# A change to a kernel

A Trainium2 kernel in Tile for eight cores. Each change is traced through the code before it is run; then its result is given, and at the end why.

## The inputs

From the reference program:

~~~python
kernel_name = 'mk_cond_resid_d2_seqx_r2_c85c95'
~~~

The reference program's inputs, by name, type and shape, before any split over the cores:

~~~text
x: bfloat16 [8, 512, 512]
cond_1024: bfloat16 [8, 512]
L0_cond_base_layer: bfloat16 [512, 512]
L0_cond_w1: bfloat16 [512, 512]
L0_cond_b1: bfloat16 [512]
L0_cond_w2: bfloat16 [512, 8192]
L0_cond_b2: bfloat16 [8192]
L0_cond_ln_g: bfloat16 [512]
L0_cond_ln_b: bfloat16 [512]
L1_cond_router_W: bfloat16 [1024, 8]
L1_cond_router_bias: bfloat16 [8]
L1_cond_w1: bfloat16 [512, 1024]
L1_cond_w3: bfloat16 [512, 1024]
L1_cond_w2: bfloat16 [1024, 512]
L1_cond_W1e: bfloat16 [8, 512, 512]
L1_cond_W2e: bfloat16 [8, 512, 512]
~~~

## The kernel

This version passes the check below.

~~~python
import concourse.bass as bass
from concourse import mybir
from concourse.libnrt import PhysicalAddress, get_dma_mask_from_physical, logical_to_physical_core_id
from concourse.masks import make_identity
from concourse.kernels.custom_comms.mesh import tile_mesh_einops_device
BF = mybir.dt.bfloat16
F32 = mybir.dt.float32
I32 = mybir.dt.int32
ACT = mybir.ActivationFunctionType
ALU = mybir.AluOpType
AX = mybir.AxisListType
ET = mybir.EngineType
ALL = ("core_a", "core_b", "hbm")
GROUPS = [list(range(8))]
P = 128
C = 512
NE = 8
SYNC = mybir.DependencyInfo(mybir.DependencyClass.Sync, mybir.DependencyReason.DATA)
NOSYNC = mybir.DependencyInfo(mybir.DependencyClass.NoSync, mybir.DependencyReason.DATA)
def input_shard_spec():
    return {
        "x": (ALL, None, None),
        "L0_cond_w2": (None, ALL),
        "L0_cond_b2": (ALL,),
    }
def kernel(tc, ins, outs):
    from contextlib import ExitStack
    with ExitStack() as st:
        body(tc, ins, outs[0], st)
def body(tc, ins, out, st):
    from contextlib import ExitStack
    nc = tc.nc
    psum = bass.MemoryType.PSUM
    wp = st.enter_context(tc.tile_pool(name="w", bufs=1))
    kp = st.enter_context(tc.tile_pool(name="k", bufs=1))
    sp = st.enter_context(tc.tile_pool(name="s", bufs=2))
    psO = st.enter_context(tc.tile_pool(name="psO", bufs=2, space=psum))
    psT = st.enter_context(tc.tile_pool(name="psT", bufs=2, space=psum))
    psM = st.enter_context(tc.tile_pool(name="psM", bufs=1, space=psum))
    MM = [psM.tile([P, C], F32, name=f"mm{i}") for i in range(4)]
    early = ExitStack()
    ep = early.enter_context(tc.tile_pool(name="early", bufs=1))
    pid = nc.vector.partition_id()
    ordered = ExitStack()
    ordered.enter_context(tc.manual_schedule(engines={ET.PE, ET.DVE, ET.Activation, ET.SP}))
    cond = ep.tile([8, C], BF, name="cond")
    nc.sync.dma_start(cond[:], ins["cond_1024"][:, :])
    lng = ep.tile([P, 4], BF, name="lng")
    lnb = ep.tile([P, 4], BF, name="lnb")
    b1 = ep.tile([P, 4], BF, name="b1")
    b2 = ep.tile([P, 2, 4], BF, name="b2")
    rW = wp.tile([P, 8, NE], BF, name="rW")
    rb = kp.tile([P, NE], BF, name="rb")
    nc.scalar.dma_start(lng[:], ins["L0_cond_ln_g"][:].rearrange("(p k) -> p k", k=4))
    nc.scalar.dma_start(lnb[:], ins["L0_cond_ln_b"][:].rearrange("(p k) -> p k", k=4))
    nc.scalar.dma_start(b1[:], ins["L0_cond_b1"][:].rearrange("(p k) -> p k", k=4))
    nc.scalar.dma_start(b2[:], ins["L0_cond_b2"][:].rearrange("(n p t) -> p n t", n=2, t=4))
    x_tok = ep.tile([P, 4, C], BF, name="x_tok")
    nc.sync.dma_start(x_tok[:], ins["x"][0].rearrange("(a p) c -> p a c", p=P))
    w1c = ep.tile([P, 4, C], BF, name="w1c")
    nc.sync.dma_start(w1c[:], ins["L0_cond_w1"][:, :].rearrange("(p k) i -> p k i", k=4))
    w2c = [ep.tile([P, 4, C], BF, name=f"w2c{n}") for n in range(2)]
    for n in range(2):
        nc.sync.dma_start(w2c[n][:], ins["L0_cond_w2"][:, n * C : (n + 1) * C].rearrange("(p k) i -> p k i", k=4))
    base = [ep.tile([P, 2, C], BF, name=f"base{n}") for n in range(2)]
    nc.scalar.dma_start(rb[:], ins["L1_cond_router_bias"][:].partition_broadcast(P))
    for n in range(2):
        nc.sync.dma_start(base[n][:], ins["L0_cond_base_layer"][n * 256 : (n + 1) * 256, :].rearrange("(a p) c -> p a c", p=P))
    w1 = wp.tile([P, 2, 4, C], BF, name="w1")
    w3 = wp.tile([P, 2, 4, C], BF, name="w3")
    w2 = wp.tile([P, 8, C], BF, name="w2")
    W1e = [wp.tile([P, 2, 4, C], BF, name=f"W1e{i}") for i in range(4)]
    W2e = [wp.tile([P, 4, C], BF, name=f"W2e{e}") for e in range(NE)]
    def load_up(t, name, n):
        return nc.sync.dma_start(t[:, n], ins[name][:, n * C : (n + 1) * C].rearrange("(a p) e -> p a e", p=P))
    load_up(w1, "L1_cond_w1", 0)
    ident = kp.tile([P, P], BF, name="ident")
    make_identity(nc, ident[:])
    ones = kp.tile([P, P], BF, name="ones")
    nc.gpsimd.memset(ones[:], 1.0)
    mhalf = kp.tile([8, 1], F32, name="mhalf")
    nc.gpsimd.memset(mhalf[:], -0.5)
    tab = [kp.tile([8, 1], F32, name=f"tab{i}") for i in range(3)]
    nc.scalar.activation(tab[0][:], mhalf[:], ACT.Gelu)
    tri = kp.tile([P, P], BF, name="tri")
    nc.gpsimd.affine_select(out=tri[:], in_=ones[:], compare_op=ALU.is_gt, fill=0.0, base=0,
                            pattern=[[1, P]], channel_multiplier=-1)
    iow = kp.tile([P, NE], F32, name="iow")
    for e in range(NE):
        nc.gpsimd.memset(iow[:, e : e + 1], float(NE - e))
    ioti = ep.tile([P, C], I32, name="ioti")
    nc.gpsimd.iota(ioti[:], pattern=[[1, C]], base=-256, channel_multiplier=0)
    iot = kp.tile([P, C], BF, name="iot")
    nc.gpsimd.tensor_copy(iot[:], ioti[:])
    wz = kp.tile([P, C], BF, name="wz")
    nc.vector.memset(wz[:], 0.0)
    st6 = kp.tile([8, 6], F32, name="st6")
    nc.vector.bn_stats(st6[:], cond[:])
    mv = kp.tile([8, 2], F32, name="mv")
    nc.vector.bn_aggr(mv[:], st6[:])
    rstd = kp.tile([8, 1], F32, name="rstd")
    vareps = kp.tile([8, 1], F32, name="vareps")
    nc.vector.tensor_scalar(vareps[:], mv[:, 1:2], 1e-5, None, op0=ALU.add)
    nc.gpsimd.tensor_tensor(rstd[:], vareps[:], mhalf[:], op=ALU.pow)
    b1f = kp.tile([P, 4], F32, name="b1f")
    nc.gpsimd.tensor_copy(b1f[:], b1[:])
    ident2 = kp.tile([P, P], BF, name="ident2")
    nc.vector.tensor_scalar(ident2[:], ident[:], 2.0, None, op0=ALU.mult)
    ln = ep.tile([8, C], BF, name="ln")
    nc.vector.tensor_scalar(ln[:], cond[:], mv[:, 0:1], rstd[:], op0=ALU.subtract, op1=ALU.mult)
    scrap = psO.tile([P, C], F32, name="scrap", tag="o")
    def keep_warm(n):
        for _ in range(n):
            nc.tensor.matmul(scrap[:], lhsT=wz[:, 0:P], rhs=wz[:], start=True, stop=True)
    keep_warm(9)
    pt = psT.tile([P, 4, 8], BF, name="pt", tag="t")
    for k in range(4):
        nc.tensor.transpose(pt[:, k, :], ln[:, k::4], ident[0:8, 0:8])
    aeg = kp.tile([P, 4, 8], F32, name="aeg")
    aeT = kp.tile([P, 4, 8], BF, name="aeT")
    nc.vector.tensor_tensor(aeg[:], pt[:], lng[:].unsqueeze(2).to_broadcast([P, 4, 8]), op=ALU.mult)
    nc.vector.tensor_tensor(aeT[:], aeg[:], lnb[:].unsqueeze(2).to_broadcast([P, 4, 8]), op=ALU.add)
    ptc = psO.tile([P, 4, 8], BF, name="ptc", tag="o")
    for k in range(4):
        nc.tensor.transpose(ptc[:, k, :], cond[:, k * P : (k + 1) * P], ident[0:8, 0:8])
    xT = ep.tile([P, 4, C], BF, name="xT")
    for k in range(4):
        ptx = psT.tile([P, C], BF, name="ptx", tag="t")
        for a in range(4):
            nc.tensor.transpose(ptx[:, a * P : (a + 1) * P], x_tok[:, a, k * P : (k + 1) * P], ident[:])
        if k % 2:
            nc.scalar.copy(xT[:, k, :], ptx[:])
        else:
            nc.vector.tensor_copy(xT[:, k, :], ptx[:])
    condT = kp.tile([P, 4, 8], BF, name="condT")
    nc.vector.tensor_copy(condT[:], ptc[:])
    condB = kp.tile([P, 4, P], BF, name="condB")
    nc.vector.tensor_copy(condB[:], condT[:, :, bass.ds(pid, 1)].to_broadcast([P, 4, P]))
    keep_warm(2)
    ph = psT.tile([P, 4, 8], F32, name="ph", tag="t")
    for i in range(4):
        for k in range(4):
            nc.tensor.matmul(ph[:, i, :], lhsT=w1c[:, k, i::4], rhs=aeT[:, k, :], start=k == 0, stop=k == 3)
    hT = kp.tile([P, 4, 8], BF, name="hT")
    for i in range(4):
        nc.scalar.activation(hT[:, i, :], ph[:, i, :], ACT.Gelu, bias=b1f[:, i : i + 1])
    nc.scalar.activation(tab[1][:], mhalf[:], ACT.Sigmoid)
    mine = ep.tile([8, 1024], BF, name="mine")
    keep_warm(2)
    px1 = [MM[j][:] for j in range(4)]
    def base_rows(k, js=range(4)):
        for j in js:
            nc.tensor.matmul(px1[j], lhsT=base[k // 2][:, k % 2, j * P : (j + 1) * P], rhs=xT[:, k, :], start=k == 0, stop=False)
    mine = ep.tile([8, 1024], BF, name="mine")
    for n in range(2):
        px = psT.tile([P, 4, 8], F32, name="px", tag="t")
        for t in range(4):
            for i in range(4):
                nc.tensor.matmul(px[:, t, :], lhsT=w2c[n][:, i, t::4], rhs=hT[:, i, :], start=i == 0, stop=i == 3)
        xb = kp.tile([P, 4, 8], BF, name=f"xb{n}")
        if n:
            for k in range(2):
                blk = base[0][:, k, k * P : (k + 1) * P]
                nc.vector.tensor_tensor(blk, blk, ident2[:], op=ALU.add)
        nc.vector.tensor_tensor(xb[:], px[:], b2[:, n, :].unsqueeze(2).to_broadcast([P, 4, 8]), op=ALU.add)
        if n:
            base_rows(0, (0, 1))
        else:
            keep_warm(2)
        pxt = psT.tile([8, 4, P], BF, name="pxt", tag="t")
        for t in range(4):
            nc.tensor.transpose(pxt[:, t, :], xb[:, t, :], ident[:])
        release = nc.scalar.copy(mine[:, n * C : (n + 1) * C].rearrange("b (p t) -> b t p", t=4), pxt[:])
    for k in range(2, 4):
        blk = base[1][:, k % 2, k * P : (k + 1) * P]
        nc.vector.tensor_tensor(blk, blk, ident2[:], op=ALU.add)
    xw = ep.tile([8, 1024], BF, name="xw")
    tile_mesh_einops_device(tc, xw[:], mine[:], rearrange="R S c -> S R c", replica_groups=GROUPS)
    base_rows(0, (2, 3))
    base_rows(1)
    base_rows(2)
    held = load_up(w3, "L1_cond_w3", 0)
    tc.add_manual_dep(held.ins, release.ins.name, SYNC, reason="behind the L0 exchange")
    nc.sync.dma_start(rW[:], ins["L1_cond_router_W"][:, :].rearrange("(a p) e -> p a e", p=P))
    load_up(w1, "L1_cond_w1", 1)
    load_up(w3, "L1_cond_w3", 1)
    for e in range(NE):
        nc.sync.dma_start(W1e[e // 2][:, e % 2], ins["L1_cond_W1e"][e].rearrange("(a p) h -> p a h", p=P))
        if e == 3:
            nc.sync.dma_start(w2[:], ins["L1_cond_w2"][:, :].rearrange("(a p) e -> p a e", p=P))
    for e in range(NE):
        nc.sync.dma_start(W2e[e][:], ins["L1_cond_W2e"][e].rearrange("(a p) h -> p a h", p=P))
    pab = psT.tile([P, 8, 8], BF, name="pab", tag="t")
    for r in range(8):
        nc.tensor.transpose(pab[:, r, :], xw[:, r::8], ident[0:8, 0:8])
    ab = kp.tile([P, 8, 8], BF, name="ab")
    nc.vector.tensor_copy(ab[:], pab[:].rearrange("p r s -> p s r"))
    base_rows(3)
    pbT = psT.tile([8, 4, P], BF, name="pbT", tag="t")
    for s in range(4):
        nc.tensor.transpose(pbT[:, s, :], ab[:, 4 + s, :], ident[:])
    bT = kp.tile([8, 4, P], BF, name="bT")
    nc.vector.tensor_copy(bT[:], pbT[:])
    uT = kp.tile([8, C], BF, name="uT")
    for n, eng in ((0, nc.scalar.copy), (1, nc.vector.tensor_copy)):
        pu = psT.tile([8, 256], F32, name="pu", tag="t")
        cols = slice(n * 256, (n + 1) * 256)
        for s in range(4):
            nc.tensor.matmul(pu[:], lhsT=ab[:, s, :], rhs=xT[:, s, cols], start=s == 0, stop=s == 3)
        eng(uT[:, cols], pu[:])
    pl = psT.tile([P, 4, NE], F32, name="pl", tag="t")
    for a in range(4):
        for k in range(4):
            nc.tensor.matmul(pl[:, a, :], lhsT=condB[:, k, :], rhs=rW[:, 4 + k, :], start=a == 0 and k == 0, stop=False)
    keep_warm(1)
    x1T = kp.tile([P, 4, C], BF, name="x1T")
    for j in range(4):
        nc.tensor.matmul(px1[j], lhsT=bT[:, j, :], rhs=uT[:], start=False, stop=True)
    keep_warm(1)
    for j in range(4):
        if j % 2:
            nc.scalar.copy(x1T[:, j, :], px1[j])
        else:
            nc.vector.tensor_copy(x1T[:, j, :], px1[j])
    for k in range(4):
        for a in range(4):
            nc.tensor.matmul(pl[:, a, :], lhsT=x1T[:, k, a * P : (a + 1) * P], rhs=rW[:, k, :], start=False, stop=a == 3 and k == 3)
    sg = kp.tile([P, 4, NE], F32, name="sg")
    nc.scalar.activation(sg[:], pl[:], ACT.Sigmoid)
    g = kp.tile([P, 8, C], BF, name="g")
    def shared_up(j, between=None, after_all=None):
        n, c = divmod(j, 4)
        pA, pB = MM[2 * (j % 2)], MM[2 * (j % 2) + 1]
        for k in range(4):
            nc.tensor.matmul(pA[:], lhsT=w1[:, n, k, c * P : (c + 1) * P], rhs=x1T[:, k, :], start=k == 0, stop=k == 3)
        sA = sp.tile([P, C], BF, name="sA")
        nc.scalar.activation(sA[:], pA[:], ACT.Silu)
        if between:
            between()
        for k in range(4):
            nc.tensor.matmul(pB[:], lhsT=w3[:, n, k, c * P : (c + 1) * P], rhs=x1T[:, k, :], start=k == 0, stop=k == 3)
        if j < 4:
            sB = sp.tile([P, C], BF, name="sB")
            nc.scalar.copy(sB[:], pB[:])
            nc.gpsimd.tensor_tensor(g[:, j, :], sA[:], sB[:], op=ALU.mult)
        else:
            nc.vector.tensor_tensor(g[:, j, :], sA[:], pB[:], op=ALU.mult)
        if after_all:
            after_all()
    x1 = kp.tile([P, 4, C], BF, name="x1")
    def x1_rows(a):
        ptx = psT.tile([P, C], BF, name="ptx1", tag="t")
        for k in range(4):
            nc.tensor.transpose(ptx[:, k * P : (k + 1) * P], x1T[:, k, a * P : (a + 1) * P], ident[:])
        nc.scalar.copy(x1[:, a, :], ptx[:])
    bc = lambda ap: ap.unsqueeze(2).to_broadcast([P, 4, NE])
    rb4 = rb[:].unsqueeze(1).to_broadcast([P, 4, NE])
    iow4 = iow[:].unsqueeze(1).to_broadcast([P, 4, NE])
    sel = kp.tile([P, 4, NE], F32, name="sel")
    nc.vector.tensor_tensor(sel[:], sg[:], rb4, op=ALU.add)
    mk2 = kp.tile([P, 2, 4, NE], F32, name="mk2")
    mcat = kp.tile([P, 4, 2, NE], BF, name="mcat")
    lt = kp.tile([P, 2, 4, NE], F32, name="lt")
    sv = [kp.tile([P, 4], F32, name=f"v{i}") for i in range(2)]
    sgm = [kp.tile([P, 4, NE], F32, name=f"sgm{i}") for i in range(2)]
    for i in range(2):
        m = kp.tile([P, 4], F32, name=f"m{i}")
        nc.vector.tensor_reduce(m[:], sel[:], axis=AX.X, op=ALU.max)
        eq = kp.tile([P, 4, NE], F32, name=f"eq{i}")
        nc.vector.tensor_tensor(eq[:], sel[:], bc(m[:]), op=ALU.is_equal)
        nc.vector.tensor_tensor(eq[:], eq[:], iow4, op=ALU.mult)
        nc.vector.tensor_reduce(m[:], eq[:], axis=AX.X, op=ALU.max)
        nc.vector.tensor_tensor(mk2[:, i], eq[:], bc(m[:]), op=ALU.is_equal)
        if i == 0:
            nc.vector.scalar_tensor_tensor(sel[:], mk2[:, 0], -1e30, sel[:], op0=ALU.mult, op1=ALU.add)
        nc.vector.tensor_tensor(lt[:, i], iow4, bc(m[:]), op=ALU.is_lt)
    nc.vector.tensor_tensor(mcat[:, :, 0, :], mk2[:, 0], mk2[:, 1], op=ALU.add)
    nc.vector.tensor_tensor(mcat[:, :, 1, :], lt[:, 0], lt[:, 1], op=ALU.add)
    shared_up(0)
    x1_rows(0)
    x1_rows(1)
    shared_up(1)
    x1_rows(2)
    x1_rows(3)
    slots = []
    def positions():
        pp = psT.tile([P, 4, NE], F32, name="pp", tag="t")
        pc = psT.tile([1, 5, NE], F32, name="pc", tag="t")
        slots.extend((pp, pc))
        for h in range(2):
            for a in (2 * h, 2 * h + 1):
                nc.tensor.matmul(pp[:, a, :], lhsT=tri[:], rhs=mcat[:, a, 0, :], start=True, stop=False)
                if a % 2:
                    nc.tensor.matmul(pp[:, a, :], lhsT=ones[:], rhs=mcat[:, a - 1, 0, :], start=False, stop=False)
                nc.tensor.matmul(pp[:, a, :], lhsT=ones[:], rhs=mcat[:, 2 * h, 1, :], start=False, stop=False)
                nc.tensor.matmul(pp[:, a, :], lhsT=ones[:], rhs=mcat[:, 2 * h + 1, 1, :], start=False, stop=True)
        for h in range(2):
            nc.tensor.matmul(pc[:, 2 * h : 2 * h + 2], lhsT=ones[:, 0:1], rhs=mcat[:, 2 * h], start=True, stop=False)
            nc.tensor.matmul(pc[:, 2 * h : 2 * h + 2], lhsT=ones[:, 0:1], rhs=mcat[:, 2 * h + 1], start=False, stop=True)
        for a in range(4):
            nc.tensor.matmul(pc[:, 4], lhsT=ones[:, 0:1], rhs=mcat[:, a, 0], start=a == 0, stop=a == 3)
    shared_up(2, positions)
    pp, pc = slots
    for i in range(2):
        nc.vector.tensor_tensor(sgm[i][:], mk2[:, i], sg[:], op=ALU.mult)
        nc.vector.tensor_reduce(sv[i][:], sgm[i][:], axis=AX.X, op=ALU.add)
    den = kp.tile([P, 4], F32, name="den")
    ok = kp.tile([P, 4], F32, name="ok")
    rec = kp.tile([P, 4], F32, name="rec")
    nc.vector.tensor_tensor(den[:], sv[0][:], sv[1][:], op=ALU.add)
    nc.vector.tensor_scalar(ok[:], den[:], 1e-9, None, op0=ALU.is_gt)
    nc.vector.tensor_scalar(den[:], den[:], 1e-9, None, op0=ALU.add)
    nc.vector.reciprocal(rec[:], den[:])
    gs = [kp.tile([P, 4], F32, name=f"g{i}") for i in range(2)]
    for i in range(2):
        nc.vector.tensor_tensor(gs[i][:], sv[i][:], rec[:], op=ALU.mult)
        nc.vector.scalar_tensor_tensor(gs[i][:], gs[i][:], -0.5, ok[:], op0=ALU.add, op1=ALU.mult)
        nc.vector.tensor_scalar(gs[i][:], gs[i][:], 0.5, None, op0=ALU.add)
    row = kp.tile([1, 4, NE], I32, name="row")
    nc.vector.tensor_scalar(row[:, 0], pc[:, 4], 1.0, None, op0=ALU.max)
    nc.vector.tensor_copy(row[:, 1:3], pc[:, 1:4:2])
    nc.vector.tensor_copy(row[:, 3], pc[:, 0])
    sm = kp.tile([P, 2, 4, NE], F32, name="sm")
    for i in range(2):
        nc.vector.scalar_tensor_tensor(sm[:, i], pp[:], -256.0, mk2[:, i], op0=ALU.add, op1=ALU.mult)
    slot = kp.tile([P, 2, 4], F32, name="slot")
    nc.vector.tensor_reduce(slot[:], sm[:], axis=AX.X, op=ALU.add)
    Pall = kp.tile([P, 4, C], BF, name="Pall")
    Pm, Pg = [Pall[:, a, :] for a in range(4)], []
    for a in range(4):
        u = [sp.tile([P, C], BF, name=f"u{i}") for i in range(2)]
        for i in range(2):
            nc.vector.tensor_scalar(u[i][:], iot[:], slot[:, i, a : a + 1], gs[i][:, a : a + 1],
                                    op0=ALU.is_equal, op1=ALU.mult)
        pg = kp.tile([P, C], BF, name=f"Pg{a}")
        nc.vector.tensor_tensor(pg[:], u[0][:], u[1][:], op=ALU.add)
        nc.vector.tensor_scalar(Pm[a], pg[:], 0.0, None, op0=ALU.is_gt)
        Pg.append(pg)
    early.close()
    lp = st.enter_context(tc.tile_pool(name="late", bufs=1, reuse_waits="tile"))
    why = "counts and exclusive prefix sums of 256 tokens' two choices by construction"
    flat = row[:].rearrange("p b e -> p (b e)")
    def registers(i, n, engines, lo, hi):
        return nc.values_load_multi_w_load_instructions(
            flat[:, i * NE : (i + n) * NE], engines=engines, min_val=lo, max_val=hi,
            skip_runtime_bounds_check_because=why)[1]
    cnt = registers(0, 1, (ET.PE, ET.Activation), 1, 512)
    bas0 = registers(1, 1, (ET.DVE, ET.Activation), 0, 512)
    bas1 = registers(2, 1, (ET.DVE, ET.Activation), 0, 512)
    cnt0 = registers(3, 1, (ET.DVE, ET.Activation), 0, 256)
    msp, msa = {}, {}
    def set_shape(e):
        msp[e] = nc.tensor.move_shape([nc.tensor.shape_register(e)], [[(1, cnt[e])]])
        msa[e] = nc.scalar.move_shape([nc.scalar.shape_register(e)], [[(1, cnt[e])]])
    def after(inst, ms):
        tc.add_manual_dep(inst.ins, ms.ins.name, NOSYNC, reason="reads the shape register")
    xg = [lp.tile([P, 4, 768], BF, name=f"xg{h}") for h in range(2)]
    for h in range(2):
        nc.gpsimd.memset(xg[h][:, :, 512:768], 0.0)
    def dispatch(h, k):
        pt2 = psT.tile([P, C], F32, name="pgat", tag="t")
        for a in (2 * h, 2 * h + 1):
            nc.tensor.matmul(pt2[:], lhsT=x1[:, a, k * P : (k + 1) * P], rhs=Pm[a], start=a % 2 == 0, stop=a % 2 == 1)
        if k % 2:
            nc.scalar.copy(xg[h][:, k, 0:512], pt2[:])
        else:
            nc.vector.tensor_copy(xg[h][:, k, 0:512], pt2[:])
    xe = {}
    def fetch0(e):
        xe[e] = sp.tile([P, 4, C], BF, name="xe", bufs=3)
        nc.vector.tensor_copy(xe[e][:, :, 0:256], xg[0][:, :, bass.ds(bas0[e], 256)])
    def fetch1(e):
        nc.vector.tensor_copy(xe[e][:, :, bass.ds(cnt0[e], 256)], xg[1][:, :, bass.ds(bas1[e], 256)])
    step = lambda h, k: (lambda: dispatch(h, k))
    shared_up(3)
    shared_up(4, step(0, 0), step(0, 1))
    shared_up(5, step(0, 2), step(0, 3))
    set_shape(0)
    set_shape(1)
    shared_up(6, step(1, 0), step(1, 1))
    set_shape(2)
    set_shape(3)
    def last_dispatch():
        dispatch(1, 2)
        dispatch(1, 3)
        for e in range(3):
            fetch0(e)
        fetch1(0)
    shared_up(7, last_dispatch)
    nc.scalar.activation(tab[2][:], mhalf[:], ACT.Gelu)
    fetch1(1)
    fetch1(2)
    he = [w1[:, 0], w1[:, 1], w3[:, 0], w3[:, 1]] + [lp.tile([P, 4, C], BF, name=f"he{e}")[:] for e in range(4, NE)]
    yT = [lp.tile([P, 4, 768], BF, name=f"yT{h}") for h in range(2)]
    GT = [kp.tile([P, 4, 2, P], BF, name=f"GT{h}") for h in range(2)]
    y = [x1T, Pall]
    o = [kp.tile([P, 2 if i < 2 else 1, 256], BF, name=f"o{i}") for i in range(6)]
    po = {}
    def bank(c, a):
        if (c, a) not in po:
            if c == 1 and a >= 2:
                po[c, a] = MM[a - 2][:, 0:256]
            elif c == 1:
                po[c, a] = psO.tile([P, 256], F32, name="po", tag="o")[:]
            else:
                t = psO.tile([P, 2, 256], F32, name="po", tag="o")
                po[c, a], po[c, a + 1] = t[:, 0, :], t[:, 1, :]
                po[c, a // 2, "both"] = t[:]
        return po[c, a]
    def mm1(e, jp):
        rp, ra = nc.tensor.shape_register(e), nc.scalar.shape_register(e)
        for j in (2 * jp, 2 * jp + 1):
            for k in range(4):
                after(nc.tensor.matmul(MM[j][:].shape_from_register(rp), lhsT=W1e[e // 2][:, e % 2, k, j * P : (j + 1) * P],
                                       rhs=xe[e][:, k, :].shape_from_register(rp), start=k == 0, stop=k == 3), msp[e])
            after(nc.scalar.activation(he[e][:, j, :].shape_from_register(ra),
                                       MM[j][:].shape_from_register(ra), ACT.Gelu), msa[e])
    def mm2(e, c):
        rp = nc.tensor.shape_register(e)
        for cc, eng in ((0, nc.scalar.copy), (1, nc.vector.tensor_copy)):
            ct = 2 * c + cc
            ps = MM[2 * (e % 2) + cc]
            for j in range(4):
                after(nc.tensor.matmul(ps[:].shape_from_register(rp), lhsT=W2e[e][:, j, ct * P : (ct + 1) * P],
                                       rhs=he[e][:, j, :].shape_from_register(rp), start=j == 0, stop=j == 3), msp[e])
            eng(yT[0][:, ct, bass.ds(bas0[e], 256)], ps[:, 0:256])
            eng(yT[1][:, ct, bass.ds(bas1[e], 256)], ps[:, bass.ds(cnt0[e], 256)])
    def down(c, units):
        for u in units:
            a, j = divmod(u, 8)
            nc.tensor.matmul(bank(c, a), lhsT=g[:, j, a * P : (a + 1) * P], rhs=w2[:, j, c * 256 : (c + 1) * 256],
                             start=j == 0 and (a % 2 == 0 or c == 1), stop=False)
    def gate_rows(h):
        pgt = psT.tile([P, 4, 2, P], BF, name="pgt", tag="t")
        for i in range(4):
            for a in range(2):
                nc.tensor.transpose(pgt[:, i, a, :], Pg[2 * h + a][:, i * P : (i + 1) * P], ident[:])
        nc.scalar.copy(GT[h][:], pgt[:])
    def y_rows(h, c, part):
        cols = slice(c * 256, (c + 1) * 256)
        pty = psT.tile([P, 2, 256], BF, name="pty", tag="t")
        for i in range(2):
            for cc in range(2):
                at = (2 * part + i) * P
                nc.tensor.transpose(pty[:, i, cc * P : (cc + 1) * P], yT[h][:, 2 * c + cc, at : at + P], ident[:])
        eng = nc.scalar.copy if part else nc.vector.tensor_copy
        eng(y[h][:, 2 * part : 2 * part + 2, cols], pty[:])
    def combine(c, tiles):
        cols = slice(c * 256, (c + 1) * 256)
        h = tiles[0] // 2
        for i in range(4):
            for a in tiles:
                nc.tensor.matmul(bank(c, a), lhsT=GT[h][:, i, a % 2, :], rhs=y[h][:, i, cols],
                                 start=False, stop=a == tiles[-1] and i == 3)
        if len(tiles) == 2:
            to, acc, rows = o[h][:], po[c, h, "both"], x1[:, 2 * h : 2 * h + 2, cols]
        else:
            to, acc, rows = o[2 + tiles[0]][:, 0, :], bank(c, tiles[0]), x1[:, tiles[0], cols]
        nc.vector.scalar_tensor_tensor(to, acc, 1.0 / 3.0, rows, op0=ALU.mult, op1=ALU.add)
    unit = iter(range(32))
    take = lambda n: [next(unit) for _ in range(n)]
    for e in range(NE):
        mm1(e, 0)
        down(0, take(1))
        if e in (0, 3):
            gate_rows(e // 3)
        if e + 4 < NE:
            set_shape(e + 4)
        down(0, take(1))
        mm1(e, 1)
        if e + 3 < NE:
            fetch0(e + 3)
            fetch1(e + 3)
    for e in range(NE):
        mm2(e, 0)
        down(0, take(2))
    unit = iter(range(32))
    for e in range(NE):
        mm2(e, 1)
        if e < 2:
            y_rows(e, 0, 0)
            y_rows(e, 0, 1)
        elif e < 4:
            combine(0, (0, 1) if e == 2 else (2, 3))
        elif e < 7:
            down(1, take(3))
    down(1, take(6))
    y_rows(0, 1, 0)
    y_rows(0, 1, 1)
    down(1, take(1))
    combine(1, (0,))
    combine(1, (1,))
    down(1, take(4))
    y_rows(1, 1, 0)
    y_rows(1, 1, 1)
    down(1, take(4))
    combine(1, (2,))
    down(1, take(8))
    combine(1, (3,))
    ordered.close()
    recv = [W1e[i][:].rearrange("p n k (r c) -> p (n k r) c", c=C) for i in range(4)]
    pieces = [(0, 2, 0, recv[0]), (2, 2, 0, recv[1])]
    pieces += [(a, 1, 256, recv[2 + a // 2][:, :, a % 2 * 256 : a % 2 * 256 + 256]) for a in range(4)]
    with tc.collective(replica_groups=GROUPS, shared_outs=recv, sems=6) as tcc:
        for arm in tc.SwitchCoreId([ET.Pool, ET.SP], n=256):
            rank = arm.logical % 8
            first = arm.logical - rank
            phys = lambda r: logical_to_physical_core_id(first + r, arm.node_id_4, trn_type="TRN2")
            dst = phys(0)
            if rank:
                pa = PhysicalAddress.from_phys(dst, node_id=arm.node_id_4)
                mask = get_dma_mask_from_physical(arm.pa.phys, dst)
                for i, (_, _, _, to) in enumerate(pieces):
                    tcc.remote_dma(to[:, rank, :], o[i][:].rearrange("p a c -> p (a c)"), remote_sem=tcc.sems[i],
                                   pid=pa.pnc, routing_id=pa.rid, dma_engine_mask=mask)
            else:
                tcc.wait_entry_barrier(synchronizes=recv)
                total = sum(get_dma_mask_from_physical(phys(r), dst).bit_count() for r in range(1, 8))
                def own(i):
                    t, n, c, _ = pieces[i]
                    nc.sync.dma_start(out[0, t * P : (t + n) * P, c : c + 256].rearrange("(a p) c -> p a c", p=P), o[i][:])
                for i, (t, n, c, at) in enumerate(pieces):
                    if i in (0, 2):
                        own(i)
                        own(i + 1)
                    elif i >= 4:
                        own(i)
                    tcc.wait_inc(tcc.sems[i], total, acquire=[at])
                    for a in range(n):
                        nc.sync.dma_start(
                            out[1:8, (t + a) * P : (t + a + 1) * P, c : c + 256].rearrange("r p c -> p r c"),
                            at[:, 1:8, a * 256 : (a + 1) * 256])
~~~

## The check

Each version is built for the chip and then run in the instruction-level simulator with its race detector on. The run must end, and the outputs must be finite and agree with the reference within bounds. A version can fail by a data race, a semaphore race, a deadlock, NaN or inf, wrong values, a read of memory that it has not written, or a refusal by the build. The simulator fills memory that was never written with NaN and refuses most reads of bytes that still belong to an earlier tile. Tile gives a tile its slot at its first write; tiles of one tag take their slots in the order in which the code first writes them, while other ready work may be reordered; a deadlock over slots is found when the kernel is built. The race detector takes semaphore waits and drains, with what follows from them, as order. Queue order serves between TensorE's matmuls and transposes, except in the row-tile case below; on another engine it does not order a compute instruction's write after an earlier compute instruction's read, whatever the distance. It also counts as data races, when nothing orders them, two engines on one PSUM bank and 32-partition quadrant, reads included; two matmuls from different row tiles of one tiling mode into one bank and quadrant; and two Pool instructions in which different Q7 cores both read or both write the same 16 partitions, the cores being counted from each operand's start partition. A wait on an engine's compute instruction covers its earlier compute instructions. Most reads of SBUF or PSUM bytes last written under another tensor's name are refused, padding included.

## Change 1, to the kernel above

~~~diff
--- before.py
+++ after.py
@@ -377,14 +377,15 @@
     shared_up(5, step(0, 2), step(0, 3))
     set_shape(0)
     set_shape(1)
+    fetch0(0)
     shared_up(6, step(1, 0), step(1, 1))
+    fetch0(1)
+    fetch0(2)
     set_shape(2)
     set_shape(3)
     def last_dispatch():
         dispatch(1, 2)
         dispatch(1, 3)
-        for e in range(3):
-            fetch0(e)
         fetch1(0)
     shared_up(7, last_dispatch)
     nc.scalar.activation(tab[2][:], mhalf[:], ACT.Gelu)
@@ -419,7 +420,9 @@
         rp = nc.tensor.shape_register(e)
         for cc, eng in ((0, nc.scalar.copy), (1, nc.vector.tensor_copy)):
             ct = 2 * c + cc
-            ps = MM[2 * (e % 2) + cc]
+            ps = MM[2 * (e % 2) + cc] if c or e % 3 < 2 else psT.tile([P, C], F32, name="ps", tag="t")
+            if not c and e % 3 < 2:
+                ps = MM[2 * (e % 3) + cc]
             for j in range(4):
                 after(nc.tensor.matmul(ps[:].shape_from_register(rp), lhsT=W2e[e][:, j, ct * P : (ct + 1) * P],
                                        rhs=he[e][:, j, :].shape_from_register(rp), start=j == 0, stop=j == 3), msp[e])
@@ -462,8 +465,8 @@
     for e in range(NE):
         mm1(e, 0)
         down(0, take(1))
-        if e in (0, 3):
-            gate_rows(e // 3)
+        if e in (3, 5):
+            gate_rows((e - 3) // 2)
         if e + 4 < NE:
             set_shape(e + 4)
         down(0, take(1))
@@ -473,21 +476,26 @@
             fetch1(e + 3)
     for e in range(NE):
         mm2(e, 0)
-        down(0, take(2))
+        down(0, take(2 if e < NE - 1 else 1))
+    last = unit
     unit = iter(range(32))
     for e in range(NE):
         mm2(e, 1)
         if e < 2:
-            y_rows(e, 0, 0)
-            y_rows(e, 0, 1)
+            y_rows(0, 0, e)
+            down(0, [next(last)] if e else [])
         elif e < 4:
-            combine(0, (0, 1) if e == 2 else (2, 3))
+            y_rows(1, 0, e - 2)
+            if e == 2:
+                combine(0, (0, 1))
+        elif e == 4:
+            combine(0, (2, 3))
         elif e < 7:
             down(1, take(3))
     down(1, take(6))
     y_rows(0, 1, 0)
     y_rows(0, 1, 1)
-    down(1, take(1))
+    down(1, take(4))
     combine(1, (0,))
     combine(1, (1,))
     down(1, take(4))
~~~

### Trace

1. Hunks in order.
 - Dispatch: `fetch0(0)` moves before `shared_up(6, ...)`, and `fetch0(1)`, `fetch0(2)` move after it. This touches tag "xe" (3 slots) and `xg[0]`.
 - `mm2`: for c=0, `ps` now goes round three pairs: `MM[0..1]` for e%3=0, `MM[2..3]` for e%3=1, and two new `psT` tiles named "ps", tag "t" (2 slots), for e%3=2. For c=1 it remains `MM[2*(e%2)+cc]`.
 - `gate_rows` moves from e=0,3 to e=3,5. This touches tag "t", `Pg` and `GT`.
 - Tail: `down(0, ...)` units are regrouped with an iterator `last`; `y_rows` and `combine` for c=0 are spread over e=0..4; `down(1, take(1))` becomes `take(4)`. This touches tags "o" and "t", `y[0]` and `y[1]`.

2. Moved fetches. Does `fetch0(0)` read `xg[0]` before it is written? It reads `xg[0][:, :, bass.ds(bas0[e], 256)]`. Columns 0:512 of k=0..3 are written by `dispatch(0, 0)` to `dispatch(0, 3)`, called from `shared_up(4, step(0, 0), step(0, 1))` and `shared_up(5, step(0, 2), step(0, 3))`. Columns 512:768 come from the `memset`. All stand earlier in the code, so Tile records the dependencies. `bas0` is loaded for DVE before. Three xe tiles fill three slots, and the first reuse is still `fetch0(3)` after `mm1(0, 1)`. `fetch1(0)` remains after dispatches (1,2) and (1,3), and after `fetch0(0)`. Only the place on the DVE queue changes.

3. Unit counts, c=0. The mm1 loop takes 2 x 8 = 16. The first mm2 loop takes 2 x 7 + 1 = 15, reaching units 0..30. `down(0, [next(last)] if e else [])` gives an empty list at e=0 and unit 31 (a=3, j=7) at e=1. `last` holds the old iterator, bound before `unit` is replaced. All 32 run before `combine(0, (0, 1))` at e=2.

4. Unit counts, c=1. The branch `e < 7` is now reached at e=5 and 6 only: 3+3=6. Then 6 gives 12 and 4 gives 16, so units 0..15 (a=0 and a=1) are done before `combine(1, (0,))` and `combine(1, (1,))`. Then 4+4=8 completes a=2, and 8 completes a=3. The total is 32, without a StopIteration.

5. Tag "o". Does `bank(1, 0)` meet a held slot? The c=0 tiles are read out by `combine(0, (0, 1))` at e=2 and `combine(0, (2, 3))` at e=4. The first c=1 matmul is at e=5 and `bank(1, 1)` first comes at unit 8, after e=7. Both slots' last readers precede those writes in the code, so no slot cycle forms. `bank(1, 2)` is `MM[0]`, used from unit 16, after mm2(6,1) evacuated it.

6. y order. `y_rows(0, 0, 0)` and `(0, 0, 1)` run at e=0 and 1 and fill i=0..3 of `y[0]` columns 0:256 before the combine at e=2. `y_rows(1, 0, 0)` and `(1, 0, 1)` run at e=2 and 3, and the combine of tiles 2,3 comes at e=4. `yT` ct 0 and 1 are complete after the c=0 loop. `gate_rows(0)` at e=3 and `gate_rows(1)` at e=5 both precede the combines. The order closes with the combine lines themselves.

7. `mm2` bank allocation. The conditional picks a psT tile exactly for c=0 and e=2 or 5, with the shape [P, 512] F32 = 2048 bytes, one bank. The tag's slot is already one bank, so PSUM remains 2+2+4=8 banks. For e%3<2, the second statement replaces `ps` by `MM[2 * (e % 3) + cc]`, indices 0..3. Each psT tile's two readers directly follow its four matmuls, so its slot is released.

8. What is written to the new tile and what is read from it? The write is `nc.tensor.matmul(ps[:].shape_from_register(rp), ...)`, with the shape set by `move_shape(..., [[(1, cnt[e])]])`. So only columns 0..cnt[e]-1 are written. The reads are `ps[:, 0:256]` and `ps[:, bass.ds(cnt0[e], 256)]`, fixed at 256 columns.

9. Do the reads stay inside cnt[e]? 512 tokens with two choices each give 1024 entries over 8 experts, on average 128 per expert, about 64 per half. With cnt=128 and cnt0=64, columns 0..127 are written, 0..255 are read by the first copy and 64..319 by the second. In general the second read ends at cnt0+256, while the writing ends at cnt0+cnt1. It stays inside only if cnt1=256, that is if every token of the second half chose this expert. For both e=2 and e=5 that is implausible with drawn inputs.

10. Why do the MM tiles tolerate this over-read? `MM` is allocated once, and `base_rows` and `shared_up` write all 512 columns under the same tile. The columns beyond cnt are then old finite values of that tile. They are overwritten in `yT` by later experts, or meet zero rows of `GT`.

11. What lies in the psT slots at e=2? The last users of tag "t" are the `pgt` tiles from `gate_rows(0)` and `gate_rows(1)`, each 4 x 2 x 128 bf16 = 2048 bytes, a full bank. So columns cnt[2]..255 of the new "ps" were last written under `pgt`. Nothing memsets the tile. The stated check refuses most reads of bytes last written under another tensor's name. At e=5 the slots hold the e=2 tiles, again other tiles.

12. Would the build refuse first? The tile has writers before its readers, and the extent is in a register, so the printed lines give the builder no static count. Operands are legal: TensorE writes PSUM, and ScalarE and VectorE read one PSUM input. The failure therefore belongs to the simulator, at the first `nc.scalar.copy` of `ps[:, 0:256]` in mm2(2, 0).

13. Weighing. Fetches, unit counts, gate rows and combines close. The one fault is the over-read of the fresh psT tile beyond cnt[2], which is met on every schedule because it depends on counts and not timing. Ordering is covered by Tile's dependencies, so no race is expected before it. The forecast is a refused read of bytes that still hold another tile's data.

Verdict before the run: it reads memory that it has not written, or goes out of bounds (chance of passing: 7 in 100).

### Result

The version read memory that it had not written, or went out of bounds.

~~~text
concourse.bass_interp.WorkerFailure: Worker process crashed during simulation: 1 (exit code 1), 2 (exit code 1), 3 (exit code 1), 4 (exit code 1), 5 (exit code 1), 6 (exit code 1), 7 (exit code 1), 8 (exit code 1)
Worker 1 raised RuntimeError: Attempt to read data for psum tensor ps_1124 (id: 40) accessed memory that's potentially conflicting with
- pgt_964 (line 437, id: 37)
(The other workers' errors are in this exception's `raised`, and on stderr.)
~~~

## Trying a fix

Steps 8 and 11 found this: the refused tensor `ps_1124` (id 40) is the fresh "ps" tile, and `pgt_964` (id 37, line 437) is the `gate_rows` tile whose bytes remain beyond `cnt[e]`. The tile needs all 512 columns written under its own name.

~~~diff
--- before.py
+++ after.py
@@ -424,4 +424,6 @@
             if not c and e % 3 < 2:
                 ps = MM[2 * (e % 3) + cc]
+            elif not c:
+                nc.tensor.matmul(ps[:], lhsT=wz[:, 0:P], rhs=wz[:], start=True, stop=True)
             for j in range(4):
                 after(nc.tensor.matmul(ps[:].shape_from_register(rp), lhsT=W2e[e][:, j, ct * P : (ct + 1) * P],
~~~

The zero matmul fills all 512 columns, and the furthest read ends at 256 + 256 = 512. It precedes the expert's matmuls on the TensorE queue, and their `start` lets them overwrite the first `cnt[e]` columns. `wz` lives in `kp`, so it is still held. No bank is added, and the slot's previous readers are awaited at this earlier first write. The remaining risk is a second fault in the moved tail, though its unit counts and slot order close. Chance of passing: 88 in 100.

The patched version passed the check.

The run confirms that a full-width first write of the fresh tile ends the refusal, and that the moved fetches, gate rows and combines pass together in the patched version, which was not run on a chip. The patch ends the refused read and keeps the three-pair rotation. It only quiets the check: the columns that it fills with zeros never reach the outputs, which are the same without it. It adds four 512-column matmuls, one for each fresh "ps" tile. The fixed 256-column reads remain.

## Why change 1 failed

The rule comes from the statement of the check: most reads of bytes last written under another tensor's name are refused, so where a copy's fixed-width read goes further than a register-shaped write, the columns beyond that write must have been written under the same name. Before the change, the once-allocated `MM` tiles protected the same over-read, since `base_rows` and `shared_up` had written all 512 columns of each.

A chip would likely be unharmed by the unpatched read (not run). Each half has 256 x 2 = 512 entries, so surplus `yT` columns are rewritten by later experts or lie at 512 and above, which `y_rows` never reads. `pgt` was already evacuated by its copy.

The trace in hindsight. The forecast was right. Steps 8, 9 and 11 decided it. Step 12 placed it at the copy in `mm2(2, 0)`, which the message does not name but fits.

Step 10 is false in "or meet zero rows of `GT`": each half fills all 512 slots (256 tokens x 2 choices), so there are no spare rows. Surplus columns of the last experts fall at 512 and above, and `y_rows` reads only up to 3 x 128 + 128 = 512.

The unit counts recount correctly (31 + 1 for c=0; 6 + 6 + 4 + 4 + 4 + 8 = 32 for c=1). The patched version keeps every hunk and passes, which settles the doubts on fetches, gate rows and combines, taken together, for the check.

To carry over. When a register-shaped matmul output moves from a long-lived PSUM tile to a fresh pool tile, compare the written extent with every fixed-width read, and ask which earlier tile last wrote the rest of that bank.
